# A change to a kernel

A Trainium2 kernel in raw Bass. Each change is traced through the code before it is run; then its result is given, and at the end why.

## The inputs

From the reference program:

~~~python
kernel_name = 'mk_early_fusion_d2_tok_img1024_r4_c97f48'
~~~

The reference program's inputs, by name, type and shape:

~~~text
x: float32 [4, 1, 512, 256]
txt: float32 [4, 77, 256]
L0_tok_w_qkv: float32 [768, 256]
L0_tok_b_qkv: float32 [768]
L0_tok_w_out: float32 [256, 256]
L0_tok_b_out: float32 [256]
L0_attn_A_log: float32 [256, 16]
L0_attn_D_skip: float32 [256]
L0_attn_dt_proj_w: float32 [256, 64]
L0_attn_dt_proj_b: float32 [256]
L0_attn_x_proj_w: float32 [96, 256]
L0_ffn_router_w: float32 [256, 14]
L0_ffn_w1: float32 [14, 256, 512]
L0_ffn_b1: float32 [14, 512]
L0_ffn_w2: float32 [14, 512, 256]
L0_ffn_b2: float32 [14, 256]
L1_attn_Wq: float32 [256, 256]
L1_attn_bq: float32 [256]
L1_attn_Wk: float32 [256, 256]
L1_attn_bk: float32 [256]
L1_attn_Wv: float32 [256, 256]
L1_attn_bv: float32 [256]
L1_ffn_wg: float32 [256, 128]
L1_ffn_we: float32 [128, 256, 256]
~~~

## The kernel

This version passes the check below. Parts that the changes do not touch are left out, as marked.

~~~python
import concourse.bass as bass
from concourse import mybir
from contextlib import ExitStack
def fusion_kernel(nc, A, out):
    F32, BF16, FP16, U32 = mybir.dt.float32, mybir.dt.bfloat16, mybir.dt.float16, mybir.dt.uint32
    ALU, ACT, AX = mybir.AluOpType, mybir.ActivationFunctionType, mybir.AxisListType
    P = 128
    NB, S, D = 4, 512, 256
    TXT = 77
    L = S + TXT
    LP = L + 1
    KC = D // P
    QT = S // P
    NT = QT + 1
    H, HD = 16, D // 16
    HG = H // 4
    HR = 32
    NU = HG * QT
    SLOTS = 4
    NS = 16
    RANK = 64
    EPS = 1e-5
    LT = NT * P
# ... lines 24 to 29 left out
    DW = D + 1
# ... lines 31 to 33 left out
    NE1, FF = 14, 512
# ... lines 35 to 37 left out
    NF = NT * (NB - 1)
    PAIRS = [(t, min(t + 2, NF)) for t in range(0, NF, 2)] + [(t, t + 1) for t in range(NF, NB * NT)]
    NPF = (NF + 1) // 2
    ctx = ExitStack()
    with ctx:
        def sb(name, shape, dt=F32):
            return ctx.enter_context(nc.sbuf_tensor(name, shape, dt))
        def sem(name):
            return ctx.enter_context(nc.semaphore(name))
        def dram(name, shape, dt=F32):
            return nc.dram_tensor(name, shape, dt).ap()
        ps = ctx.enter_context(nc.psum_tensor("ps", [P, 8, 512], F32))
        Hs = sb("Hs", [P, NB * NT, D])
        ident = sb("ident", [P, P])
# ... lines 52 to 64 left out
        def eb(name, shape, dt=F32):
            return early.enter_context(nc.sbuf_tensor(name, shape, dt))
# ... lines 67 to 72 left out
        bo = eb("bo", [P, D])
# ... lines 74 to 82 left out
        xpw = eb("xpw", [P, KC, 96])
        dtw = eb("dtw", [RANK, D])
        dtb = eb("dtb", [P, KC])
        dskd = eb("dskd", [P, KC, P])
# ... lines 87 to 93 left out
        xn = eb("xn", [P, NT, D])
        uT = eb("uT", [P, KC, LP])
        xpo = eb("xpo", [96, LP])
# ... lines 97 to 102 stand in the diff
        bc = eb("bc", [P, SLOTS, 2, LP])
        dA = eb("dA", [P, 2, KC, LP])
        dBu = eb("dBu", [P, 2, KC, LP])
        hst = eb("hst", [P, 2, KC, LP])
        hC = eb("hC", [P, 3, KC, LP])
        yS = eb("yS", [P, KC, LP])
# ... lines 109 to 111 left out
        def lb(name, shape, dt=F32):
            return late.enter_context(nc.sbuf_tensor(name, shape, dt))
# ... lines 114 to 116 left out
        xa = lb("xa", [P, G, DW])
        xaT = lb("xaT", [P, 2, 2, KC, P])
        rw = lb("rw", [P, KC, NE1])
        tri = lb("tri", [P, P], BF16)
        onesm = lb("onesm", [P, P], BF16)
# ... lines 122 to 129 left out
        first = lb("first", [P, G])
        hot = lb("hot", [P, G, NE1], BF16)
        cntA = lb("cntA", [P, NE1, NF])
        cumA = lb("cumA", [P, NE1, NF])
        cntB = lb("cntB", [P, NE1, NT])
# ... lines 135 to 166 left out
        last = ExitStack()
        def tb(name, shape, dt=F32):
            return last.enter_context(nc.sbuf_tensor(name, shape, dt))
# ... lines 170 to 205 left out
        def qb(name, shape, dt=F32):
            return turn4.enter_context(nc.sbuf_tensor(name, shape, dt))
# ... lines 208 to 225 left out
        bc_dram = dram("bc_dram", [NB, 2 * NS, LP])
# ... lines 227 to 235 left out
        x_in = sem("x_in")
        out_done = sem("out_done")
        pool_init = sem("pool_init")
# ... lines 239 to 245 stand in the diff
        act_v = sem("act_v")
        pe_s = sem("pe_s")
        dve_max = sem("dve_max")
# ... lines 249 to 253 left out
        act_ot = sem("act_ot")
        pe_ot = sem("pe_ot")
        dve_rsum = sem("dve_rsum")
        dve_vals = sem("dve_vals")
        pe_vt = sem("pe_vt")
        act_vt = sem("act_vt")
# ... lines 260 to 267 left out
        act_ut = sem("act_ut")
# ... lines 269 to 271 left out
        bc_in = [sem(f"bc_in{k}") for k in range(SLOTS)]
        pe_dt = sem("pe_dt")
        act_sp = sem("act_sp")
        dve_delta = sem("dve_delta")
        dve_dtu = sem("dve_dtu")
        act_dA = sem("act_dA")
# ... lines 278 to 286 stand in the diff
        dve_h2 = sem("dve_h2")
        late_in = sem("late_in")
        w_in = sem("w_in")
# ... lines 290 to 296 left out
        act_xaT = sem("act_xaT")
# ... lines 298 to 300 left out
        pe_rank = sem("pe_rank")
        dve_slots = sem("dve_slots")
# ... lines 303 to 375 left out
        tail = ps[:, 5:8, :].rearrange("p b s -> p (b s)")
# ... lines 377 to 382 left out
        def gated(k):
            return hC[:, k % 3, :, :]
# ... lines 385 to 389 left out
        Y_ROUNDS = ((0, 2), (2, 4), (4, 5))
# ... lines 391 to 408 left out
        def score_banks(b, v):
            lo, hi = score_set(b, v)
# ... lines 411 to 416 left out
        def turned_banks(b, v):
            lo, hi = turned_set(b, v)
            return slice(lo, hi + 1)
        def turned_free(b, v):
            before = [n for n in range(max(0, v - 3), v) if turned_set(b, n) == turned_set(b, v)]
# ... lines 422 to 431 stand in the diff
            return range(min(NU, 16 * n // 9), min(NU, 16 * (n + 1) // 9))
        def pieces(lo, hi):
            cuts = [lo] + [x for x in (S, 2 * S) if lo < x < hi] + [hi]
            return list(zip(cuts[:-1], cuts[1:]))
        A = {n: a.bitcast(BF16) if n in ("tri", "onesm", "tri5") else a for n, a in A.items()}
        block = ctx.enter_context(nc.Block())
        @block.sync
        def _(q):
# ... lines 440 to 443 left out
            q.dma_start(ident[:, :], A["ident"]).then_inc(consts_in, 16)
# ... lines 445 to 447 left out
            q.dma_start(bo[:, :], bias_rows("bo")).then_inc(consts_in, 16)
            q.dma_start(xpw[:, :, :], A["xpwT"]).then_inc(consts_in, 16)
            q.dma_start(dtw[:, :], A["dtwT"]).then_inc(consts_in, 16)
            q.dma_start(dtb[:, :], A["dtb"]).then_inc(consts_in, 16)
            q.dma_start(dskd[:, :, :], A["dskd"]).then_inc(consts_in, 16)
# ... lines 453 to 455 left out
            for b in range(NB):
                q.dma_start(Hs[0:TXT, b * NT + QT, :], A["txt"][b]).then_inc(txt_in, 16)
            def load_x(b):
                q.wait_ge(pe_v, 2 * b)
                q.wait_ge(pe_q, 2 * HG * b)
                q.dma_start(xT[:, :, :], A["xT"][b]).then_inc(x_in, 16)
            def spread(b, n):
# ... lines 463 to 469 stand in the diff
            q.dma_start(xs_dram.rearrange("(j p) d -> p j d", p=P),
                        zeros[:, :].rearrange("p (o d) -> p o d", o=1).to_broadcast([P, MT, DW])).then_inc(zero_out, 16)
            q.dma_start(ys_dram.rearrange("(j p) d -> p j d", p=P),
                        zeros[:, 0:D].rearrange("p (o d) -> p o d", o=1).to_broadcast([P, G, D])).then_inc(zero_out, 16)
            q.dma_start(xs5_dram.rearrange("(j p) d -> p j d", p=P),
                        zeros[:, :].rearrange("p (o d) -> p o d", o=1).to_broadcast([P, NP2, DW])).then_inc(zero_out, 16)
            q.dma_start(ys5_dram.rearrange("(j p) d -> p j d", p=P),
                        zeros[:, 0:D].rearrange("p (o d) -> p o d", o=1).to_broadcast([P, 2 * G, D])).then_inc(zero_out, 16)
            for b in range(NB):
                q.wait_ge(act_xp, b + 1)
                q.dma_start(bc_dram[b], xpo[RANK:96, :]).then_inc(bc_out, 16)
                q.wait_ge(bc_out, 16 * (b + 1))
                if 0 < b < NB - 1:
                    q.wait_ge(dve_hC, NS * b)
# ... lines 484 to 487 left out
                if b == NB - 1:
                    q.wait_ge(dve_h1, 2 * NB)
                    for dst, name in ((rw[:, :, :], "rw"), (tri[:, :], "tri"), (onesm[:, :], "onesm"), (real[:, :], "real"),
                                      (iota1[:, :], "iota1"), (iota128[:, :], "iota128"), (ramp[:, :], "ramp"),
                                      (keep[:, :], "keep1"), (nottoken[:, :], "nottoken")):
                        q.dma_start(dst, A[name]).then_inc(late_in, 16)
                    q.dma_start(home[:, :], A["home1"]).then_inc(late_in, 16)
# ... lines 495 to 501 stand in the diff
                        steps = NS - SLOTS
                        for e in range(NE1 * (n - SLOTS) // steps, NE1 * (n - SLOTS + 1) // steps):
                            q.dma_start(W2[:, e:e + 1, :, :], A["w2"][:, e:e + 1]).then_inc(w_in, 16)
            q.dma_start(b2r[:, :, :].rearrange("p e d -> p (e d)"),
                        A["b2"].rearrange("(o e) d -> o (e d)", o=1).to_broadcast([P, NE1 * D])).then_inc(b2_in, 16)
            q.wait_ge(dve_te0, 1)
            q.wait_ge(dve_slots, 2)
# ... lines 509 to 536 left out
            for dst, name in ((w4[:, :, :], "w4T"), (bqk4[:, :], "bqk4"), (mask4[:, :], "mask4")):
                q.dma_start(dst, A[name]).then_inc(w4_in, 16)
# ... lines 539 to 545 left out
            for dst, name in ((wg[:, :, :], "wg"), (tri5[:, :, :], "tri5"), (home5[:, :], "home5"), (nottoken5[:, :], "nottoken"),
                              (iota5[:, :], "iota5")):
                q.dma_start(dst, A[name]).then_inc(last_in, 16)
# ... lines 549 to 585 left out
        def _(pe):
# ... lines 587 to 639 left out
            def scores(b, u, g):
# ... lines 641 to 648 left out
                elif b == 1 and v == 2 * QT + 1:
                    pe.wait_ge(dve_vals, 2)
# ... lines 651 to 678 left out
            def turn_tokens(b, room):
# ... lines 680 to 682 left out
                for c in range(KC):
                    for i in range(NT):
                        at = c * LT + P * i
                        m = nc.tensor.transpose(room[:, at:at + P], xn[:, i, P * c:P * (c + 1)], ident[:, :])
                m.then_inc(pe_ut, 1)
            def project_x(b, room):
                pe.wait_ge(act_ut, b + 1)
# ... lines 690 to 693 left out
            def project_dt_part(b, room, c):
                pe.wait_ge(act_xp, b + 1)
                for lo, hi in pieces(c * LP, (c + 1) * LP):
                    m = nc.tensor.matmul(room[:, lo:hi], dtw[:, P * c:P * (c + 1)], xpo[0:RANK, lo - c * LP:hi - c * LP], start=True, stop=True)
                if c == KC - 1:
                    m.then_inc(pe_dt, 1)
            def project_dt(b, room):
# ... lines 701 to 710 stand in the diff
                project(b, 0, 1)
                pe.wait_ge(consts_in, 16 * N_CONSTS)
# ... lines 713 to 741 left out
            def weighted(b, n):
# ... lines 743 to 748 left out
                elif j == 0:
                    pe.wait_ge(act_ot, HG * b + hg)
                for hh in range(4):
# ... lines 752 to 765 stand in the diff
                    for i in range(QT):
                        m = nc.tensor.transpose(ps[:, i, P * hg:P * (hg + 1)], OT[:, hg, P * i:P * (i + 1)], ident[:, :])
                if HG - 1 in hgs:
                    m.then_inc(pe_ot, 1)
            def turn_values(b, half):
                pe.wait_ge(dve_vals, 2 * b + half + 1)
                for i in range(2):
                    for c in range(KC):
                        at = P * (KC * i + c)
                        m = nc.tensor.transpose(ps[:, half, at:at + P], vals[:, 2 * half + i, P * c:P * (c + 1)], ident[:, :])
                m.then_inc(pe_vt, 1)
            def project_out(b, half):
                pe.wait_ge(act_vt, 2 * b + half + 1)
                for i in range(2):
                    for c in range(KC):
# ... lines 781 to 794 stand in the diff
                    pe.wait_ge(y_odd, 8 * NS * (b + 1))
                if b < NB - 2:
                    if r == 0:
# ... lines 798 to 812 stand in the diff
            def first_back():
                for u in range(NU):
# ... lines 815 to 874 left out
            def back_ahead(eb, cb):
# ... lines 876 to 890 left out
                room = low if eb == NB - 1 else tail
                turn_tokens(eb, room)
# ... lines 893 to 928 stand in the diff
                    pe.wait_ge(late_in, 16 * N_LATE)
                if p >= NPF:
                    pe.wait_ge(dve_xaT, p + 1 - NPF)
                else:
                    pe.wait_ge(act_xaT, p + 1)
                for t in range(*PAIRS[p]):
                    for c in range(KC):
                        m = nc.tensor.matmul(ps[:, 2, NE1 * t:NE1 * (t + 1)], xaT[:, p % 2, t - PAIRS[p][0], c, :], rw[:, c, :],
                                             start=(c == 0), stop=(c == KC - 1))
                m.then_inc(pe_lg, 1)
            def route_rank(part):
                tiles = slice(NF, G) if part else slice(0, NF)
                width = NE1 * (tiles.stop - tiles.start)
                pe.wait_ge(dve_hot, part + 1)
# ... lines 943 to 950 stand in the diff
                    if p > NPF:
                        route_logits(p - 1)
                route_logits(len(PAIRS) - 1)
# ... lines 954 to 1009 left out
            def rank(b, banks, part):
# ... lines 1011 to 1015 left out
                def earlier():
                    return hsum[:, (b - 1) % 2, :, :].rearrange("p k e -> p (k e)")
                for t in range(2 * part, min(2 * part + 2, NT)):
                    dst = ps[:, banks[part], D * (t % 2):D * (t % 2 + 1)]
# ... lines 1020 to 1031 left out
            def causal():
                def turned(b):
                    for i in range(NT):
                        pe.wait_ge(act_xn4, NT * b + i + 1)
                        for c in range(KC):
                            dst = ps[:, c, P * i:P * (i + 1)] if i < QT else ps[:, 2, P * c:P * (c + 1)]
# ... lines 1038 to 1060 left out
                def attend(b):
                    last = b == NB - 1
# ... lines 1063 to 1185 left out
        def _(act):
# ... lines 1187 to 1190 left out
            def take_v(b, half):
                act.wait_ge(pe_v, 2 * b + half + 1)
                nc.scalar.activation(Vh[:, 2 * half:2 * half + 2, :, 0:HD].rearrange("p i h d -> p (i h) d"),
                                     ps[:, v_bank(b), :].rearrange("p (h d) -> p h d", d=HD), ACT.Copy).then_inc(act_v, 1)
            def standard_deviations(b):
# ... lines 1196 to 1198 left out
                nc.scalar.activation(rstd[:, :], rstd[:, :], ACT.Exp, scale=-0.5).then_inc(act_std, 1)
# ... lines 1200 to 1204 left out
            def take_u(b, room):
                act.wait_ge(pe_ut, b + 1)
                nc.scalar.activation(uT[:, :, :], room[:, 0:KC * LT].rearrange("p (c t) -> p c t", c=KC)[:, :, 0:LP], ACT.Copy).then_inc(act_ut, 1)
            def take_x(b, room):
                act.wait_ge(pe_xp, b + 1)
                nc.scalar.activation(xpo[:, :], room[0:96, 0:LP], ACT.Copy).then_inc(act_xp, 1)
            def softplus(b, room):
                act.wait_ge(pe_dt, b + 1)
# ... lines 1213 to 1218 left out
                nc.scalar.activation(sp[:, :, :], sp[:, :, :], ACT.Exp, scale=-1.0).then_inc(act_sp, 1)
                act.wait_ge(act_sp, 3 * b + 2)
                nc.scalar.activation(sp[:, :, :], sp[:, :, :], ACT.Ln, bias=1.0).then_inc(act_sp, 1)
            def decay(b, n):
# ... lines 1223 to 1225 left out
                if k >= 2:
                    act.wait_ge(dve_scan, k - 1)
                nc.scalar.activation(dA[:, k % 2, 0, :], delta[:, 0, :], ACT.Exp, scale=acol[:, n:n + 1])
                nc.scalar.activation(dA[:, k % 2, 1, 1:LP], delta[:, 1, 1:LP], ACT.Exp, scale=acol[:, NS + n:NS + n + 1]).then_inc(act_dA, 1)
            def exps(b, n):
# ... lines 1231 to 1233 left out
                for g in range(2):
                    act.wait_ge(pe_st, 2 * k + g + 1)
                    nc.scalar.activation(Ph[:, n % 2, 2 * g:2 * g + 2, :], ps[:, turned_banks(b, 2 * n + g), :], ACT.Exp, scale=float(HD) ** -0.5).then_inc(act_p, 1)
            def take_o(b, hg):
                act.wait_ge(pe_pv, NU * b + QT * (hg + 1))
                nc.scalar.activation(OT[:, hg, :], ps[:, 4, :], ACT.Copy).then_inc(act_ot, 1)
            def take_vals(b, half):
                act.wait_ge(pe_vt, 2 * b + half + 1)
                nc.scalar.activation(valsT[:, half, :, :, :].rearrange("p i c t -> p (i c t)"), ps[:, half, :],
                                     ACT.Copy).then_inc(act_vt, 1)
            def begin_sum(b):
                if b:
                    act.wait_ge(pe_yt, y_count(b - 1, 2))
# ... lines 1247 to 1255 stand in the diff
                    take_q(0, hg, 1)
                take_v(0, 0)
                take_v(0, 1)
# ... lines 1259 to 1288 left out
            def back_ahead(eb, cb):
# ... lines 1290 to 1321 left out
                    if n == 14:
                        take_x(eb, room)
                softplus(eb, room)
# ... lines 1325 to 1343 stand in the diff
                nc.scalar.activation(lrstd[:, tiles], lrstd[:, tiles], ACT.Ln).then_inc(ln_std, 1)
                act.wait_ge(ln_std, 2 * (base + b) + 1)
                nc.scalar.activation(lrstd[:, tiles], lrstd[:, tiles], ACT.Exp, scale=-0.5).then_inc(ln_std, 1)
            def route_rows(p):
                act.wait_ge(ln_done, (PAIRS[p][1] - 1) // NT + 1)
                for t in range(*PAIRS[p]):
                    v = nc.scalar.activation(xa[:, t, 0:D], Hs[:, t, :], ACT.Identity, bias=lbias[:, t:t + 1], scale=lrstd[:, t:t + 1])
                v.then_inc(act_xa, 1)
            def route_turned(p):
                act.wait_ge(pe_xaT, p + 1)
# ... lines 1354 to 1360 stand in the diff
                    route_rows(p)
                act.wait_ge(dve_ex, 2)
                nc.scalar.activation(lg[:, :, :], lg[:, :, :], ACT.Exp).then_inc(act_ex, 1)
                def turned(j, u, first):
                    act.wait_ge(pe_xg, j + 1)
                    if not first:
                        act.wait_ge(pe_up, j - 1)
                    nc.scalar.activation(xgT[:, u, :, :], ps[:, u, 0:D].rearrange("p (c t) -> p c t", c=KC), ACT.Copy).then_inc(act_xg, 1)
# ... lines 1369 to 1392 left out
            def deviations(b):
# ... lines 1394 to 1397 left out
                nc.scalar.activation(lrstd5[:, tiles], lrstd5[:, tiles], ACT.Exp, scale=-0.5).then_inc(act_std5, 1)
            def rows5(t):
                act.wait_ge(dve_ln5, t // NT + 1)
                nc.scalar.activation(xa5[:, t, 0:D], Hs[:, t, :], ACT.Identity, bias=lbias5[:, t:t + 1],
                                     scale=lrstd5[:, t:t + 1]).then_inc(act_xa5, 1)
            def turned5(t, bank):
# ... lines 1404 to 1406 left out
                nc.scalar.activation(xaT5[:, t % 2, :, :].rearrange("p c t -> p (c t)"), ps[:, bank, 0:D], ACT.Copy).then_inc(act_xaT5, 1)
# ... lines 1408 to 1414 left out
            def causal():
# ... lines 1416 to 1418 left out
                def rows(b, i):
                    if i == 0:
                        act.wait_ge(ln_done, NB + b + 1)
                    nc.scalar.activation(xn4[:, i, :], Hs[:, NT * b + i, :], ACT.Identity, bias=lbias[:, NT * b + i:NT * b + i + 1],
                                         scale=lrstd[:, NT * b + i:NT * b + i + 1]).then_inc(act_xn4, 1)
# ... lines 1424 to 1428 left out
                def attend(b):
                    last = b == NB - 1
# ... lines 1431 to 1463 left out
            def two_experts():
# ... lines 1465 to 1475 left out
                for j in range(NP2):
# ... lines 1477 to 1479 left out
                    nc.scalar.activation(xgT5[:, j % 2, :, :], ps[:, j % 2, 0:D].rearrange("p (c t) -> p c t", c=KC), ACT.Copy).then_inc(act_xg5, 1)
            act.preload_act_table_set("natural_log_exp_and_others")
            act.wait_ge(bqk_in, 16)
            act.wait_ge(pool_init, 6)
            take_q(0, 0, 0)
            take_q(0, 0, 1)
# ... lines 1486 to 1492 stand in the diff
            for b in range(1, NB - 1):
                front(b + 1, b)
# ... lines 1495 to 1500 left out
        def _(pool):
            nc.gpsimd.memset(Hs[:, :, :].rearrange("p (b i) d -> p b i d", i=NT)[:, :, QT, :], 0.0).then_inc(pool_init, 1)
# ... lines 1503 to 1508 left out
            def add_state(b, n):
                k = NS * b + n
                y, landed = ((yS, y_even), (yodd, y_odd))[n % 2]
                if n == 0:
                    pool.wait_ge(act_ys, b + 1)
                elif n == 1 and b:
                    pool.wait_ge(pe_yt, y_count(b - 1, 2))
                if b or n >= 2:
                    pool.wait_ge(landed, 8 * NS * b + 16 * (n // 2))
                pool.wait_ge(dve_hC, k + 1)
                if n == 1:
                    nc.gpsimd.dma_start(y[:, :, :], gated(k)).then_inc(landed, 16)
                else:
                    nc.gpsimd.dma_start(y[:, :, :], gated(k), accum_op=ALU.add).then_inc(landed, 16)
# ... lines 1523 to 1526 left out
            nc.gpsimd.tensor_copy(xa[:, :, D:DW].rearrange("p g o -> p (g o)"), home[:, :]).then_inc(pool_home, 1)
            pool.wait_ge(zero_out, 64)
            pool.wait_ge(pool_home, 1)
            for part, tiles in enumerate((range(NF), range(NF, G))):
                pool.wait_ge(act_xa, len(PAIRS) if part else NPF)
                pool.wait_ge(dve_slots, part + 1)
# ... lines 1533 to 1571 left out
        def _(dve):
# ... lines 1573 to 1603 left out
            def input_size(b):
                dve.wait_ge(dve_delta, b + 1)
                nc.vector.tensor_tensor(dtu[:, :, :], delta[:, :, :], uT[:, :, :], ALU.mult).then_inc(dve_dtu, 1)
            def drive(b, n):
# ... lines 1608 to 1610 left out
                dve.wait_ge(bc_in[k % SLOTS], 16 * (k // SLOTS + 1))
                if k >= 2:
                    dve.wait_ge(dve_scan, k - 1)
                nc.vector.tensor_tensor(dBu[:, k % 2, :, :], dtu[:, :, :], bc[:, k % SLOTS, 0:1, :].to_broadcast([P, KC, LP]),
                                        ALU.mult).then_inc(dve_dBu, 1)
            def recurrence(b, n):
# ... lines 1617 to 1633 stand in the diff
                dve.wait_ge(pe_ot, b + 1)
                def acc(half):
# ... lines 1636 to 1638 left out
                for half in range(2):
                    dve.wait_ge(dve_rsum, 2 * b + half + 1)
                    nc.vector.tensor_tensor(vals[:, 2 * half:2 * half + 2, :].rearrange("p i (h d) -> p i h d", d=HD), acc(half)[:, :, :, 0:HD],
                                            rsum[:, half, :, :, :].to_broadcast([P, 2, H, HD]), ALU.mult).then_inc(dve_vals, 1)
            def residual(b):
                for half in range(2):
                    dve.wait_ge(pe_o, 2 * b + half + 1)
                    at = b * NT + 2 * half
                    nc.vector.tensor_tensor(Hs[:, at:at + 2, :], ps[:, (2, 0)[half], :].rearrange("p (i d) -> p i d", i=2),
                                            bo[:, :].rearrange("p (o d) -> p o d", o=1).to_broadcast([P, 2, D]), ALU.add).then_inc(dve_h1, 1)
            def add_y(b, r):
                dve.wait_ge(pe_yt, y_count(b, r))
                at = b * NT
# ... lines 1652 to 1669 stand in the diff
            def unit_maxima(b, u):
                maxima(b, u, 0)
# ... lines 1672 to 1736 left out
            def last_scan():
                b = NB - 1
                for n in range(NS):
# ... lines 1740 to 1759 stand in the diff
            n3 = [0]
            def link3(ins):
                n3[0] += 1
                ins.then_inc(c3, 1)
                dve.wait_ge(c3, n3[0])
# ... lines 1765 to 1780 left out
            def route_choice(part):
# ... lines 1782 to 1788 left out
                dve.wait_ge(pe_lg, len(PAIRS) if part else NPF)
# ... lines 1790 to 1792 left out
                link3(nc.vector.tensor_tensor(pos[:, tiles, :], pos[:, tiles, :], order, ALU.mult))
                link3(nc.vector.tensor_reduce(first[:, tiles], pos[:, tiles, :], AX.X, ALU.max))
                link3(nc.vector.tensor_tensor(first[:, tiles], first[:, tiles], nottoken[:, tiles], ALU.add))
                nc.vector.tensor_tensor(hot[:, tiles, :], order, per_tile(first), ALU.is_equal).then_inc(dve_hot, 1)
                nc.vector.tensor_tensor(lg[:, tiles, :], lg[:, tiles, :], per_tile(slotf), ALU.subtract).then_inc(dve_ex, 1)
            def place(tiles, cum, part):
# ... lines 1799 to 1805 stand in the diff
                link3(nc.vector.tensor_reduce(slotf[:, tiles], pos[:, tiles, :], AX.X, ALU.add))
                nc.vector.tensor_tensor(slots[:, tiles], slotf[:, tiles], nottoken[:, tiles], ALU.add).then_inc(dve_slots, 1)
            def tiles_of(counts, out):
                steps = [P, NE1, G]
                link3(nc.vector.tensor_tensor(big[:, :, 0:G], counts.to_broadcast(steps),
                                              iota128[:, :].rearrange("p (o g) -> p o g", o=1).to_broadcast(steps), ALU.is_gt))
                link3(nc.vector.tensor_reduce(out[:, :], big[:, :, 0:G], AX.X, ALU.add))
            def ended(ends, out):
                pairs = [P, MT, NE1]
                which = big[:, :, :].rearrange("p a b -> p (a b)").rearrange("p (m e) -> p m e", e=NE1)
                link3(nc.vector.tensor_tensor(which, ends[:, :].rearrange("p (o e) -> p o e", o=1).to_broadcast(pairs),
                                              ramp[:, :].rearrange("p (m o) -> p m o", o=1).to_broadcast(pairs), ALU.is_le))
                link3(nc.vector.tensor_reduce(out[:, :], which, AX.X, ALU.add))
            def by_expert(v, n):
                return v[:, :].rearrange("p (e o) -> p e o", o=1).to_broadcast([P, NE1, n])
            def route_places():
# ... lines 1822 to 1828 stand in the diff
                tiles_of(cumA[:, :, NF - 1:NF], ntile)
                link3(nc.vector.tensor_tensor_scan(tend[:, :], ones1[:, :], ntile[:, :], 0.0, ALU.mult, ALU.add))
                link3(nc.vector.tensor_tensor(toff[:, :], tend[:, :], ntile[:, :], ALU.subtract))
                link3(nc.vector.tensor_scalar(toff[:, :], toff[:, :], float(P), None, ALU.mult))
                link3(nc.vector.tensor_tensor(cumA[:, :, :], cumA[:, :, :], cntA[:, :, :], ALU.subtract))
# ... lines 1834 to 1842 left out
            def route_turned(p):
                dve.wait_ge(pe_xaT, p + 1)
                dve.wait_ge(pe_lg, p - 1)
                nc.vector.tensor_copy(xaT[:, p % 2, 0, :, :].rearrange("p c t -> p (c t)"), ps[:, p % 2, 0:D]).then_inc(dve_xaT, 1)
            def route_last_places():
# ... lines 1848 to 1854 stand in the diff
                tiles_of(total[:, :].rearrange("p (e o) -> p e o", o=1), more)
                link3(nc.vector.tensor_tensor(more[:, :], more[:, :], ntile[:, :], ALU.subtract))
                link3(nc.vector.tensor_tensor_scan(tend3[:, :], ones1[:, :], more[:, :], tend[:, NE1 - 1:NE1], ALU.mult, ALU.add))
                link3(nc.vector.tensor_tensor(jump[:, :], tend3[:, :], more[:, :], ALU.subtract))
# ... lines 1859 to 1874 left out
            def merged_stats(t):
                dve.wait_ge(dve_h3, t + 1)
                nc.vector.bn_stats(lst[:, t, :], Hs[:, t, :]).then_inc(ln_chain, 1)
# ... lines 1878 to 1963 left out
            def first_rows(b, banks, part):
# ... lines 1965 to 1969 left out
                for t in tiles:
                    for k in range(2):
                        ins = nc.vector.tensor_tensor_reduce(out=junk[:, t, k, :], in0=hot5[:, NT * b + t, k, :],
                                                             in1=ps[:, banks[part], D * (t % 2) + NE2 * k:D * (t % 2) + NE2 * (k + 1)],
                                                             scale=1.0, scalar=0.0, op0=ALU.mult, op1=ALU.add,
# ... lines 1975 to 1986 left out
            def second_counts(b, taken):
                for t in range(NT):
                    ins = nc.vector.tensor_tensor_reduce(out=junk[:, t, 2, :], in0=hot5[:, NT * b + t, 1, :], in1=taken,
                                                         scale=1.0, scalar=0.0, op0=ALU.mult, op1=ALU.add,
# ... lines 1991 to 2087 left out
            def two_experts():
# ... lines 2089 to 2116 left out
                nc.vector.tensor_tensor(w5[:, :, :], best[:, :, :], best[:, :, 0:1].to_broadcast([P, G, 2]), ALU.subtract).then_inc(dve_ex5, 1)
# ... lines 2118 to 2135 left out
                for b in range(NB):
                    dve.wait_ge(yg_in[b], 16 + 16)
                    for k in range(2):
                        for t in range(NT * b, NT * (b + 1)):
                            if k:
                                dve.wait_ge(dve_h5, 2 * NT * b + t - NT * b + 1)
                            nc.vector.scalar_tensor_tensor(out=Hs[:, t, :], in0=yg5[:, b, k, t - NT * b, :], scalar=w5[:, t, k:k + 1],
                                                           in1=Hs[:, t, :], op0=ALU.mult, op1=ALU.add).then_inc(dve_h5, 1)
# ... lines 2144 to 2155 stand in the diff
            for b in range(1, NB - 1):
                front(b + 1, b)
                back_ahead(b + 1, b)
# ... lines 2159 to 2162 left out
def layouts(x, txt, L0_tok_w_qkv, L0_tok_b_qkv, L0_tok_w_out, L0_tok_b_out, L0_attn_A_log, L0_attn_D_skip,
# ... lines 2164 to 2185 left out
    def rows(v):
        return np.tile(np.asarray(v, np.float32), (128, 1))
    dskd = np.zeros((128, 2, 128), np.float32)
# ... lines 2189 to 2241 left out
~~~

## The check

Each version is built for the chip and then run in the instruction-level simulator with its race detector on. The run must end, and the outputs must be finite and agree with the reference within bounds. A version can fail by a data race, a semaphore race, a deadlock, NaN or inf, wrong values, a read of memory that it has not written, or a refusal by the build. The simulator fills memory that was never written with NaN and refuses most reads of bytes that still belong to an earlier tile.

## Change 1, to the kernel above

~~~diff
--- before.py
+++ after.py
@@ -97,6 +97,7 @@
         xb = eb("xb", [P, KC, LP])
         sp = eb("sp", [P, KC, LP])
         eb("room", [P, 632])
+        cT = eb("cT", [P, NT, 2 * NS])
         acol = eb("acol", [P, KC * NS])
         delta = eb("delta", [P, KC, LP])
         dtu = eb("dtu", [P, KC, LP])
@@ -239,7 +240,6 @@
         act_acol = sem("act_acol")
         dve_init = sem("dve_init")
         pe_bo = sem("pe_bo")
-        dve_bo = sem("dve_bo")
         pe_q = sem("pe_q")
         act_q = sem("act_q")
         pe_v = sem("pe_v")
@@ -278,9 +278,10 @@
         dve_dBu = sem("dve_dBu")
         dve_scan = sem("dve_scan")
         dve_hC = sem("dve_hC")
-        pe_y = sem("pe_y")
+        pe_h = sem("pe_h")
+        act_g = sem("act_g")
+        pe_gs = sem("pe_gs")
         act_ys = sem("act_ys")
-        pe_skip = sem("pe_skip")
         y_even = sem("y_even")
         y_odd = sem("y_odd")
         pe_yt = sem("pe_yt")
@@ -422,10 +423,19 @@
             return 2 * NU * b + before[-1] + 1 if before else None
         def last_maxima(b, v):
             return max(n for n in range(2 * NU) if score_set(b, n) == turned_set(b, v)) + 1
-        def y_bank(b, r):
-            return (3, 4, 3)[r] if b == NB - 2 else 7
-        def y_size(b):
-            return 1 if b == NB - 1 else len(Y_ROUNDS)
+        def y_bank(b):
+            return 1 if b == NB - 2 else 7
+        def rows_of(i):
+            return P if i < QT else LP - S
+        ROWS_AT = {1: 0, 2: 1, 3: 2, 4: 3, 6: 4, 9: 5, 10: 6, 11: 7}
+        Y_AT = (3, 4, 5)
+        CHOICE = 14
+        def turned_state(q):
+            return ps[:, 3 + q % 2, :]
+        def scaled_state(q):
+            return bc[:, q % SLOTS, 1, 0:S]
+        def rank_banks(part):
+            return (3, 4) if part else (0, 1)
         def y_count(b, r):
             return len(Y_ROUNDS) * b + r + 1
         def units_ahead(n):
@@ -463,7 +473,11 @@
                 k = NS * b + n
                 if k >= SLOTS:
                     q.wait_ge(dve_dBu, k - SLOTS + 1)
-                    q.wait_ge(dve_hC, k - SLOTS + 1)
+                    q.wait_ge(dve_hC, min(k - SLOTS + 1, NS * (NB - 1)))
+                if b == NB - 1:
+                    q.dma_start(bc[:, k % SLOTS, 0, :],
+                                bc_dram[b, 2 * n:2 * n + 1].to_broadcast([P, LP])).then_inc(bc_in[k % SLOTS], 16)
+                    return
                 q.dma_start(bc[:, k % SLOTS, :, :].rearrange("p w t -> p (w t)"),
                             bc_dram[b, 2 * n:2 * n + 2].rearrange("(o w) t -> o (w t)", o=1).to_broadcast([P, 2 * LP])).then_inc(bc_in[k % SLOTS], 16)
             load_x(1)
@@ -495,7 +509,7 @@
                 for n in range(SLOTS, NS):
                     spread(b, n)
                     if b == NB - 1 and n == SLOTS:
-                        q.wait_ge(pe_y, 1)
+                        q.wait_ge(pe_gs, len(Y_ROUNDS))
                         q.wait_ge(dve_dtu, NB)
                         q.dma_start(b1c[:, :, :], A["b1c"]).then_inc(w_in, 16)
                     if b == NB - 1:
@@ -701,10 +715,17 @@
                 for c in range(KC):
                     project_dt_part(b, room, c)
             def skip(b):
-                for c in range(KC):
-                    for lo, hi in pieces(c * LP, (c + 1) * LP):
-                        nc.tensor.matmul(tail[:, lo:hi], dskd[:, c, :], uT[:, c, lo - c * LP:hi - c * LP],
-                                         start=(lo % S == 0 or lo == S), stop=False, skip_group_check=True)
+                for i in range(NT):
+                    for c in range(KC):
+                        nc.tensor.matmul(tail[0:rows_of(i), D * i + P * c:D * i + P * (c + 1)], uT[:, c, P * i:P * i + rows_of(i)], dskd[:, c, :],
+                                         start=(i % 2 == 0 and c == 0), stop=False, skip_group_check=True)
+            def turn_gates(b):
+                pe.wait_ge(act_ut, b + 1)
+                pe.wait_ge(act_ot, HG * (b + 1))
+                for i in range(NT):
+                    for c in range(KC):
+                        nc.tensor.matmul(ps[0:rows_of(i), 4, 2 * NS * i:2 * NS * (i + 1)], uT[:, c, P * i:P * i + rows_of(i)], xpw[:, c, RANK:96],
+                                             start=(c == 0), stop=(c == KC - 1))
             def first_front():
                 b = 0
                 project(b, 0, 0)
@@ -752,14 +773,27 @@
                     m = nc.tensor.matmul(ps[HR * hh:HR * (hh + 1), 4, :], Vh[:, j, 4 * hg + hh, :], Ph[:, n % 2, hh, :],
                                          start=(j == 0), stop=(j == QT - 1))
                 m.then_inc(pe_pv, 1)
-            def add_state(b, n):
-                k = NS * b + n
-                pe.wait_ge(dve_hC, k + 1)
-                state = gated(k).rearrange("p c t -> p (c t)")
-                for lo, hi in pieces(0, KC * LP):
-                    m = nc.tensor.matmul(tail[:, lo:hi], ident[:, :], state[:, lo:hi], start=False, stop=(n == NS - 1),
-                                         skip_group_check=True)
-                m.then_inc(pe_y, 1)
+            def turn_state(b, q):
+                k = NS * b + q // len(Y_ROUNDS)
+                pe.wait_ge(dve_scan, k + 1)
+                if q == 0:
+                    pe.wait_ge(dve_vals, 2 * NB)
+                elif q == 1:
+                    pe.wait_ge(act_ys, NB)
+                else:
+                    pe.wait_ge(act_g, q - 1)
+                first, last = Y_ROUNDS[q % len(Y_ROUNDS)]
+                for i in range(first, last):
+                    for c in range(KC):
+                        at = D * (i - first) + P * c
+                        m = nc.tensor.transpose(turned_state(q)[0:rows_of(i), at:at + P], hst[:, k % 2, c, P * i:P * i + rows_of(i)], ident[:, :])
+                m.then_inc(pe_h, 1)
+            def add_scaled(q):
+                pe.wait_ge(act_g, q + 1)
+                first, last = Y_ROUNDS[q % len(Y_ROUNDS)]
+                rows = rows_of(last - 1)
+                nc.tensor.matmul(tail[0:rows, D * first:D * last], ident[0:rows, 0:rows], scaled_state(q)[0:rows, 0:D * (last - first)],
+                                 start=False, stop=(q >= len(Y_ROUNDS) * (NS - 1)), skip_group_check=True).then_inc(pe_gs, 1)
             def turn_heads(b, hgs):
                 for hg in hgs:
                     pe.wait_ge(act_ot, HG * b + hg + 1)
@@ -781,14 +815,6 @@
                         m = nc.tensor.matmul(ps[:, (2, 0)[half], D * i:D * (i + 1)], valsT[:, half, i, c, :], wo[:, c, :],
                                              start=(c == 0), stop=(c == KC - 1))
                 m.then_inc(pe_o, 1)
-            def turn_y(b):
-                pe.wait_ge(act_ys, NB)
-                for i in range(NT):
-                    rows = P if i < QT else LP - S
-                    for c in range(KC):
-                        at = D * i + P * c
-                        m = nc.tensor.transpose(tail[0:rows, at:at + P], yS[:, c, P * i:P * i + rows], ident[:, :])
-                m.then_inc(pe_yt, 1)
             def turn_both(b, r):
                 if r == 0:
                     pe.wait_ge(y_even, 8 * NS * (b + 1))
@@ -798,15 +824,17 @@
                         pe.wait_ge(act_q, 2 * (HG * (b + 2) + QG))
                     else:
                         pe.wait_ge(dve_h2, y_count(b, r - 1))
-                elif r == 2:
-                    pe.wait_ge(dve_h2, y_count(b, 0))
+                elif r == 0:
+                    pe.wait_ge(act_vt, 2 * NB)
+                else:
+                    pe.wait_ge(dve_h2, y_count(b, r - 1))
                 first, last = Y_ROUNDS[r]
                 for i in range(first, last):
                     rows = P if i < QT else LP - S
                     tokens = slice(P * i, P * i + rows)
                     for c in range(KC):
                         at = D * (i - first) + P * c
-                        dst = ps[0:rows, y_bank(b, r), at:at + P]
+                        dst = ps[0:rows, y_bank(b), at:at + P]
                         nc.tensor.matmul(dst, yS[:, c, tokens], ident[:, :], start=True, stop=False)
                         m = nc.tensor.matmul(dst, yodd[:, c, tokens], ident[:, :], start=False, stop=True)
                 m.then_inc(pe_yt, 1)
@@ -893,36 +921,42 @@
                 if eb < NB - 1:
                     project(eb + 1, QG, 1)
                 project_x(eb, room)
+                if eb == NB - 1:
+                    turn_gates(eb)
                 project_dt(eb, room)
                 if eb < NB - 1:
                     project_v(eb + 1, 0)
             def last_scan():
                 b = NB - 1
                 skip(b)
-                for r in range(len(Y_ROUNDS)):
-                    turn_both(b - 1, r)
+                rounds = len(Y_ROUNDS)
                 for n in range(NS):
-                    if 0 <= n - 1 < NPF:
-                        route_turn(n - 1)
-                    if 0 <= n - 2 < NPF:
-                        route_logits(n - 2)
-                    if n == 11:
+                    for q in range(rounds * n, rounds * (n + 1)):
+                        turn_state(b, q)
+                        if q >= 2:
+                            add_scaled(q - 2)
+                    if n in Y_AT:
+                        turn_both(b - 1, Y_AT.index(n))
+                    if n - 1 in ROWS_AT:
+                        route_turn(ROWS_AT[n - 1])
+                    if n - 2 in ROWS_AT:
+                        route_logits(ROWS_AT[n - 2])
+                    if n == CHOICE:
                         route_rank(0)
-                    if n >= 2:
-                        add_state(b, n - 2)
-                add_state(b, NS - 2)
-                add_state(b, NS - 1)
-                turn_y(b)
+                add_scaled(rounds * NS - 2)
+                add_scaled(rounds * NS - 1)
             def route_turn(p):
                 pe.wait_ge(act_xa, p + 1)
                 if p >= NPF + 2:
                     pe.wait_ge(dve_xaT, p - 1 - NPF)
-                elif p >= 2:
-                    pe.wait_ge(act_xaT, p - 1)
+                elif p >= NPF:
+                    pe.wait_ge(dve_slots, 1)
+                elif p:
+                    pe.wait_ge(act_xaT, p)
                 for t in range(*PAIRS[p]):
                     for c in range(KC):
                         at = D * (t - PAIRS[p][0]) + P * c
-                        m = nc.tensor.transpose(ps[:, p % 2, at:at + P], xa[:, t, P * c:P * (c + 1)], ident[:, :])
+                        m = nc.tensor.transpose(ps[:, p % 2 if p >= NPF else 0, at:at + P], xa[:, t, P * c:P * (c + 1)], ident[:, :])
                 m.then_inc(pe_xaT, 1)
             def route_logits(p):
                 if p == 0:
@@ -943,8 +977,9 @@
                 if part:
                     pe.wait_ge(dve_slots, 1)
                 chosen = hot[:, tiles, :].rearrange("p g e -> p (g e)")
-                nc.tensor.matmul(ps[:, 3, 0:width], tri[:, :], chosen, start=True, stop=True)
-                nc.tensor.matmul(ps[:, 4, 0:width], onesm[:, :], chosen, start=True, stop=True).then_inc(pe_rank, 1)
+                earlier, all_rows = rank_banks(part)
+                nc.tensor.matmul(ps[:, earlier, 0:width], tri[:, :], chosen, start=True, stop=True)
+                nc.tensor.matmul(ps[:, all_rows, 0:width], onesm[:, :], chosen, start=True, stop=True).then_inc(pe_rank, 1)
             def one_expert():
                 for p in range(NPF, len(PAIRS)):
                     route_turn(p)
@@ -1247,9 +1282,24 @@
                 for c in range(KC):
                     v = nc.scalar.activation(yS[:, c, :], uT[:, c, :], ACT.Copy, scale=dsk[:, c:c + 1])
                 v.then_inc(act_ys, 1)
-            def take_y(b):
-                act.wait_ge(pe_y, NS)
-                nc.scalar.activation(yS[:, :, :].rearrange("p c t -> p (c t)"), tail[:, 0:KC * LP], ACT.Copy).then_inc(act_ys, 1)
+            def take_gates():
+                act.wait_ge(pe_dt, NB)
+                nc.scalar.activation(cT[:, 0:QT, :], ps[:, 4, 0:2 * NS * QT].rearrange("p (i k) -> p i k", k=2 * NS), ACT.Copy)
+                nc.scalar.activation(cT[0:rows_of(QT), QT, :], ps[0:rows_of(QT), 4, 2 * NS * QT:2 * NS * NT], ACT.Copy).then_inc(act_ys, 1)
+            def scale_state(q):
+                n = q // len(Y_ROUNDS)
+                act.wait_ge(pe_h, q + 1)
+                if q == 0:
+                    act.wait_ge(act_ys, NB)
+                    act.wait_ge(dve_hC, NS * (NB - 1))
+                elif q >= SLOTS:
+                    act.wait_ge(pe_gs, q - SLOTS + 1)
+                first, last = Y_ROUNDS[q % len(Y_ROUNDS)]
+                for i in range(first, last):
+                    rows, at = rows_of(i), D * (i - first)
+                    v = nc.scalar.activation(scaled_state(q)[0:rows, at:at + D], turned_state(q)[0:rows, at:at + D], ACT.Copy,
+                                             scale=cT[0:rows, i, 2 * n + 1:2 * n + 2])
+                v.then_inc(act_g, 1)
             def first_front():
                 for hg in range(1, HG):
                     take_q(0, hg, 0)
@@ -1325,19 +1375,25 @@
                 if eb < NB - 1:
                     take_v(eb + 1, 0)
                 else:
+                    take_gates()
                     decay(eb, 0)
             def last_scan():
                 b = NB - 1
+                rounds = len(Y_ROUNDS)
                 for n in range(NS):
                     if n + 1 < NS:
                         decay(b, n + 1)
-                    if n == 3:
+                    if n:
+                        for r in range(rounds):
+                            scale_state(rounds * (n - 1) + r)
+                    if n == Y_AT[-1] + 2:
                         route_deviations(b - 1)
-                    if n < NPF:
-                        route_rows(n)
-                    if 0 <= n - 1 < NPF:
-                        route_turned(n - 1)
-                take_y(b)
+                    if n in ROWS_AT:
+                        route_rows(ROWS_AT[n])
+                    if n - 1 in ROWS_AT:
+                        route_turned(ROWS_AT[n - 1])
+                for r in range(rounds):
+                    scale_state(rounds * (NS - 1) + r)
             def route_deviations(b, base=0):
                 tiles = slice(NT * b, NT * (b + 1))
                 act.wait_ge(ln_stats, base + b + 1)
@@ -1354,7 +1410,7 @@
                 if p >= 2:
                     act.wait_ge(pe_lg, p - 1)
                 n = PAIRS[p][1] - PAIRS[p][0]
-                nc.scalar.activation(xaT[:, p % 2, 0:n, :, :].rearrange("p m c t -> p (m c t)"), ps[:, p % 2, 0:D * n], ACT.Copy).then_inc(act_xaT, 1)
+                nc.scalar.activation(xaT[:, p % 2, 0:n, :, :].rearrange("p m c t -> p (m c t)"), ps[:, 0, 0:D * n], ACT.Copy).then_inc(act_xaT, 1)
             def one_expert():
                 route_deviations(NB - 1)
                 for p in range(NPF, len(PAIRS)):
@@ -1486,7 +1542,7 @@
             act.wait_ge(consts_in, 16 * N_CONSTS)
             nc.scalar.activation(acol[:, :], alog[:, :], ACT.Exp).then_inc(act_acol, 1)
             first_front()
-            act.wait_ge(dve_init, 1)
+            act.wait_ge(dve_init, 2)
             first_back()
             first_chain()
             back_ahead(1, 0)
@@ -1617,17 +1673,17 @@
                 k = NS * b + n
                 dve.wait_ge(dve_dBu, k + 1)
                 dve.wait_ge(act_dA, k + 1)
-                if k >= 2:
+                if k >= NS * (NB - 1) + 2:
+                    dve.wait_ge(pe_h, len(Y_ROUNDS) * (n - 1))
+                elif k >= 2:
                     dve.wait_ge(dve_hC, k - 1)
                 nc.vector.tensor_tensor_scan(hst[:, k % 2, :, :].rearrange("p c t -> p (c t)"), dA[:, k % 2, :, :].rearrange("p c t -> p (c t)"),
                                              dBu[:, k % 2, :, :].rearrange("p c t -> p (c t)"), 0.0, ALU.mult, ALU.add).then_inc(dve_scan, 1)
             def output_gate(b, n):
                 k = NS * b + n
                 dve.wait_ge(dve_scan, k + 1)
-                if 3 <= k < NS * (NB - 1) + 3:
+                if k >= 3:
                     dve.wait_ge((y_even, y_odd)[(k - 3) % 2], 16 * ((k - 3) // 2 + 1))
-                elif k >= 3:
-                    dve.wait_ge(pe_y, n - 2)
                 nc.vector.tensor_tensor(gated(k), hst[:, k % 2, :, :], bc[:, k % SLOTS, 1:2, :].to_broadcast([P, KC, LP]),
                                         ALU.mult).then_inc(dve_hC, 1)
             def values(b):
@@ -1652,18 +1708,18 @@
                 first, last = Y_ROUNDS[r]
                 if last <= QT:
                     into = Hs[:, at + first:at + last, :].rearrange("p i d -> p (i d)")
-                    nc.vector.tensor_tensor(into, into, ps[:, y_bank(b, r), 0:D * (last - first)], ALU.add).then_inc(dve_h2, 1)
+                    nc.vector.tensor_tensor(into, into, ps[:, y_bank(b), 0:D * (last - first)], ALU.add).then_inc(dve_h2, 1)
                 else:
-                    nc.vector.tensor_tensor(Hs[0:TXT, at + QT, :], Hs[0:TXT, at + QT, :], ps[0:TXT, y_bank(b, r), 0:D], ALU.add).then_inc(dve_h2, 1)
+                    nc.vector.tensor_tensor(Hs[0:TXT, at + QT, :], Hs[0:TXT, at + QT, :], ps[0:TXT, y_bank(b), 0:D], ALU.add).then_inc(dve_h2, 1)
             def add_last_y():
                 b = NB - 1
-                dve.wait_ge(pe_yt, y_count(b, 0))
+                dve.wait_ge(pe_gs, len(Y_ROUNDS) * NS)
                 at = b * NT
                 nc.vector.tensor_tensor(Hs[:, at:at + QT, :].rearrange("p i d -> p (i d)"), Hs[:, at:at + QT, :].rearrange("p i d -> p (i d)"),
                                         tail[:, 0:QT * D], ALU.add)
                 nc.vector.tensor_tensor(Hs[0:TXT, at + QT, :], Hs[0:TXT, at + QT, :], tail[0:TXT, QT * D:NT * D], ALU.add).then_inc(dve_h2, 1)
             def y_stats(b):
-                dve.wait_ge(dve_h2, y_count(b, y_size(b) - 1))
+                dve.wait_ge(dve_h2, y_count(b, 0) if b == NB - 1 else y_count(b, len(Y_ROUNDS) - 1))
                 nc.vector.memset(tick2[:, :], 0.0)
                 for i in range(NT):
                     nc.vector.bn_stats(lst[:, NT * b + i, :], Hs[:, NT * b + i, :]).then_inc(ln_chain, 1)
@@ -1740,20 +1796,15 @@
                     if n + 1 < NS:
                         drive(b, n + 1)
                     recurrence(b, n)
-                    if n == 4:
+                    if n == Y_AT[-1] + 3:
                         route_scales(b - 1)
-                    if n:
-                        output_gate(b, n - 1)
-                    if n == 1:
-                        add_y(b - 1, 0)
-                        add_y(b - 1, 1)
-                    if n == 2:
-                        add_y(b - 1, 2)
+                    if n - 1 in Y_AT:
+                        add_y(b - 1, Y_AT.index(n - 1))
+                    if n - 1 == Y_AT[-1]:
                         y_stats(b - 1)
                         route_variances(b - 1)
-                    if n == 10:
+                    if n == CHOICE:
                         route_choice(0)
-                output_gate(b, NS - 1)
                 route_places()
                 add_last_y()
                 y_stats(b)
@@ -1799,7 +1850,7 @@
                 n = tiles.stop - tiles.start
                 dve.wait_ge(dve_hot, part + 1)
                 link3(nc.vector.tensor_tensor(pos[:, tiles, :], cum[:, :, :].rearrange("p e g -> p g e"),
-                                              ps[:, 3, 0:NE1 * n].rearrange("p (g e) -> p g e", e=NE1), ALU.add))
+                                              ps[:, rank_banks(part)[0], 0:NE1 * n].rearrange("p (g e) -> p g e", e=NE1), ALU.add))
             def store_places(tiles):
                 dve.wait_ge(dve_ex, 2 if tiles.start else 1)
                 link3(nc.vector.tensor_tensor(pos[:, tiles, :], pos[:, tiles, :], hot[:, tiles, :], ALU.mult))
@@ -1822,7 +1873,7 @@
                 tiles = slice(0, NF)
                 dve.wait_ge(pe_rank, 1)
                 nc.vector.memset(ones1[:, :], 1.0)
-                link3(nc.vector.tensor_copy(cntA[:, :, :], ps[:, 4, 0:NE1 * NF].rearrange("p (g e) -> p e g", e=NE1)))
+                link3(nc.vector.tensor_copy(cntA[:, :, :], ps[:, rank_banks(0)[1], 0:NE1 * NF].rearrange("p (g e) -> p e g", e=NE1)))
                 link3(nc.vector.tensor_tensor_scan(cumA[:, :, :].rearrange("p e g -> p (e g)"), keep[:, 0:NE1 * NF],
                                                    cntA[:, :, :].rearrange("p e g -> p (e g)"), 0.0, ALU.mult, ALU.add))
                 nc.vector.tensor_copy(sofar[:, :], cumA[:, :, NF - 1])
@@ -1848,7 +1899,7 @@
                 tiles = slice(NF, G)
                 some = [P, NT, NE1]
                 dve.wait_ge(pe_rank, 2)
-                link3(nc.vector.tensor_copy(cntB[:, :, :], ps[:, 4, 0:NE1 * NT].rearrange("p (g e) -> p e g", e=NE1)))
+                link3(nc.vector.tensor_copy(cntB[:, :, :], ps[:, rank_banks(1)[1], 0:NE1 * NT].rearrange("p (g e) -> p e g", e=NE1)))
                 link3(nc.vector.tensor_tensor_scan(cumB[:, :, :].rearrange("p e g -> p (e g)"), keep[:, NE1 * NF:],
                                                    cntB[:, :, :].rearrange("p e g -> p (e g)"), 0.0, ALU.mult, ALU.add))
                 link3(nc.vector.tensor_tensor(total[:, :], sofar[:, :], cumB[:, :, NT - 1], ALU.add))
@@ -2144,12 +2195,12 @@
             dve.wait_ge(pool_init, 6)
             dve.wait_ge(consts_in, 16 * N_CONSTS)
             dve.wait_ge(pe_bo, 1)
-            nc.vector.tensor_tensor(bo[:, :], bo[:, :], ps[:, 7, 0:D], ALU.add).then_inc(dve_bo, 1)
+            nc.vector.tensor_tensor(bo[:, :], bo[:, :], ps[:, 7, 0:D], ALU.add).then_inc(dve_init, 1)
             first_front()
             dve.wait_ge(act_acol, 1)
             nc.vector.tensor_scalar(acol[:, :], acol[:, :], -1.0, None, ALU.mult).then_inc(dve_init, 1)
             dve.wait_ge(txt_in, 16 * NB)
-            dve.wait_ge(dve_bo, 1)
+            dve.wait_ge(dve_init, 1)
             first_back()
             first_chain()
             back_ahead(1, 0)
~~~

### Trace

1. Hunks in order.
- `cT` [P,5,32] added to early SBUF after `room`.
- Semaphore `dve_bo` removed, its increment merged into `dve_init`; `pe_y` and `pe_skip` removed; `pe_h`, `act_g`, `pe_gs` added.
- `y_bank(b)` becomes 1 for batch 2, else 7. `ROWS_AT`, `Y_AT`, `CHOICE`, `turned_state` (banks 3 and 4), `scaled_state` (`bc` half 1) and `rank_banks` added.
- `spread`: the last batch loads half 0 only, and its `dve_hC` wait is capped at 48.
- The `b1c` load waits `pe_gs` 3 instead of `pe_y` 1.
- PE: `skip` now has tokens on partitions; `turn_gates` uses bank 4; `turn_state` and `add_scaled` replace `add_state` and `turn_y`; `turn_both` moves to bank 1 at n = 3, 4, 5; `route_turn` uses bank 0 for p below NPF; `route_rank` uses `rank_banks`.
- ACT: `take_gates` and `scale_state` replace `take_y`; `last_scan` is reordered.
- DVE: the scan waits `pe_h`, last-batch gating is gone, `add_last_y` waits `pe_gs` 48, rank banks change, `dve_init` waits change.

2. `dve_init`. The `bo` add increments it to 1 and the `acol` multiply to 2, both on DVE in program order. ACT waits 2 and DVE waits 1 for `bo`. The value 1 can come only from the `bo` add, since `acol` follows it on the same strict FIFO queue. Closed.

3. `skip`. LP = 512 + 77 + 1 = 590, so `rows_of(4)` = 78. `tail` columns 256·i put i = 0,1 in bank 5, i = 2,3 in bank 6 and i = 4 in bank 7. `start=(i % 2 == 0 and c == 0)` is true once per bank. Is anything in the bank left accumulating on stale bits? The Trainium skill's PSUM page says the first matmul clears the bits of the whole bank over the quadrants it writes. The first writer of banks 5 and 6 has 128 rows, and bank 7 has only the 78-row tile, so later columns overwrite and set their bits, after which `add_scaled` adds. Its widths are 512, 512 and 256, one bank each. Closed.

4. `turn_gates` and `cT`. Output is [rows,32] at columns 32·i of bank 4, groups one after another, so a later `start` leaves finished data alone. `take_o` also reads bank 4, and `pe.wait_ge(act_ot, HG * (b + 1))` = 16 covers it. `bc_dram` row 2n feeds `drive` and row 2n+1 is the gate, so column `2 * n + 1` of `cT` is the right one. `act_ys` gets 3 from `begin_sum` and 1 from `take_gates`, meeting NB = 4. `scale_state` reads `cT` only in the rows `take_gates` writes: 128 for i < 4 and 78 for i = 4. Closed.

5. Overlay. Could late tensors cover `cT` or `xpw` while they are read? The placement of the early and late stacks is in lines left out, so this stays open.

6. `scaled_state`. It writes `bc[:, q % SLOTS, 1, 0:S]`. Batch 2's last gate reads end at `dve_hC` 48, awaited at q = 0, and the last batch's DMA fills half 0 only. From q = 4, `act.wait_ge(pe_gs, q - SLOTS + 1)` frees the slot. Closed.

7. `hst`. Scan n writes slot n%2, last read by the turns of n−2, whose third increment makes `pe_h` 3(n−1). `dve.wait_ge(pe_h, len(Y_ROUNDS) * (n - 1))` matches: 3 for n = 2 and 42 for n = 15. For n = 0 and 1 the waits are `dve_hC` 47 and 48. Closed.

8. Queue orders in `last_scan`: can PE and ACT block each other? First trip. PE n = 0: `turn_state(0)` waits `dve_scan` 49; `turn_state(1)` waits `act_ys` 4; `turn_state(2)` waits `act_g` 1. ACT n = 0 issues `decay(3,1)` only. ACT n = 1 issues `decay(3,2)` (wait `dve_scan` 49), then `scale_state(0)`, `(1)`, `(2)`. `scale_state(0)` needs `pe_h` 1, already given, so `act_g` reaches 1 and PE proceeds. `scale_state(2)` brings `act_g` to 3, then `route_rows(0)` raises `act_xa` to 1.

9. Second trip. PE n = 1: q = 3 waits `act_g` 2, q = 4 waits 3, q = 5 waits 4. `act_g` 4 is `scale_state(3)`, in ACT n = 2, which needs `pe_h` 4, given by q = 3. `n - 1` = 0 is not in `ROWS_AT`, so PE has no route work here. ACT n = 2 runs `decay(3,3)`, then `scale_state(3)`, `(4)`, `(5)`, taking `act_g` to 6. Their `pe_h` needs, 4 to 6, come from PE n = 1.

10. Third trip. ACT n = 2 continues with `if n in ROWS_AT: route_rows(ROWS_AT[n])`, which is `route_rows(1)`, then `if n - 1 in ROWS_AT: route_turned(ROWS_AT[n - 1])`. Here n−1 = 1 maps to p = 0, and `route_turned(0)` begins `act.wait_ge(pe_xaT, p + 1)`, so ACT waits for `pe_xaT` 1.

PE n = 2 runs q = 6, 7, 8 before any route call. `turn_state(6)` waits `act_g` 5, `turn_state(7)` waits 6, and `turn_state(8)` waits `pe.wait_ge(act_g, q - 1)` = 7. Only then does the loop end and `route_turn(ROWS_AT[n - 1])`, that is `route_turn(0)`, issue; it alone gives the first `pe_xaT`.

11. Who supplies `act_g` 7? Each `scale_state` increments once, at `v.then_inc(act_g, 1)`, so 7 needs `scale_state(6)`. ACT issues it in n = 3, where `rounds * (n - 1) + r` = 6 at r = 0, after `route_turned(0)`. PE therefore waits for ACT's n = 3 while ACT's n = 2 waits for a PE instruction behind that wait. Could the PE wait be passed by reordering? The Trainium skill's TensorE page says matmuls stay in program order and only weight loads are pulled ahead, and a transpose is a matmul. ACT is strict FIFO. `add_scaled(6)`, issued between `turn_state(8)` and `route_turn(0)`, needs `act_g` 7 too. The cycle does not depend on timing.

12. Remaining places. `turn_both` in bank 1 follows softplus's reads, because PE has passed `dve_scan` 49, which depends on ACT's later `decay`. `add_y(2, 0)` on DVE comes at n = 4 and is never reached. NF = 15 gives NPF = 8, and `ROWS_AT` covers p = 0 to 7 once each. The rank banks 0 and 1 at n = 14 follow the last `add_y`, at n = 6.

13. Weighing. The overlay of step 5 is only possible and rests on unseen lines. The cycle of step 11 is certain on every schedule: PE stands at `act_g` 7, ACT at `pe_xaT` 1, and DVE soon after at `pe_h` 9 in `recurrence(3, 4)`. The forecast is a deadlock in the third trip of the last scan.

Verdict before the run: it deadlocks (chance of passing: 3 in 100).

### Result

The version deadlocked.

~~~text
DeadlockException: Deadlock detected!
simulate(): machine quiescent with 24 timeline(s) still parked — deadlock:
  core 0 I-2365: parked on SemWait { wait: SyncWait { sync_type: semaphore, id: 153, ant_name: Some("act_g"), wait_mode: sem_ge_imm, wait_value: Some(7), wait_reg: None }, receive_overhead_ns: 29 }
  core 0 I-287: parked on SemWait { wait: SyncWait { sync_type: semaphore, id: 149, ant_name: Some("dve_dBu"), wait_mode: sem_ge_imm, wait_value: Some(55), wait_reg: None }, receive_overhead_ns: 0 }
  core 0 I-5540: parked on SemWait { wait: SyncWait { sync_type: semaphore, id: 168, ant_name: Some("pe_xaT"), wait_mode: sem_ge_imm, wait_value: Some(1), wait_reg: None }, receive_overhead_ns: 8 }
[cut]
~~~

## Trying a fix

Step 11 found this cycle: I-2365, parked on `act_g` 7, is the PE's `turn_state(8)`; I-5540, parked on `pe_xaT` 1, is ACT's `route_turned(0)`; `dve_dBu` 55 is a dependent wait. `route_turned` must follow the next trip's `scale_state` calls.

~~~diff
--- before.py
+++ after.py
@@ -1391,6 +1391,6 @@
                     if n in ROWS_AT:
                         route_rows(ROWS_AT[n])
-                    if n - 1 in ROWS_AT:
-                        route_turned(ROWS_AT[n - 1])
+                    if n - 2 in ROWS_AT:
+                        route_turned(ROWS_AT[n - 2])
                 for r in range(rounds):
                     scale_state(rounds * (NS - 1) + r)
~~~

ACT now issues `scale_state(6)` before `route_turned(0)`, so `act_g` 7 releases the PE to give `pe_xaT` 1; the same holds for every pair. The last `route_turned(7)` falls at n = 13, and `route_logits(7)` on the PE still precedes `route_choice(0)` at n = 14. Bank 0 and `xaT` keep their waits. The remaining risk is the unseen overlay of `cT` and left-out waits, which the deadlock may have hidden. Chance of passing: 80 in 100.

The patched version passed the check.

The run confirms that `route_turned` two trips after `route_rows` breaks the cycle, and no second fault showed; the patched version was not run on a chip. The patch cures the fault and gives up one trip of lead between ACT's copy and `route_logits`. "must follow the next trip's `scale_state` calls" is too strong: `route_turn` ahead of the `turn_state` loop would break the cycle too. No other printed place needs mending.

## Why change 1 failed

The deciding rule comes from the code's waits: each queue's instructions follow in order, so a wait holds back all that stands behind it. The earlier passing kernel also had `route_turned`, but issued `route_turn` before `add_state`, which waited on `dve_hC`, not directly on an ACT semaphore.

A chip would hang too: the Trainium skill's page on debugging hangs names unsatisfiable semaphore waits as a cause (not run).

The trace in hindsight. Steps 10 and 11 decided it.

Step 13 is false in one place: "DVE soon after at `pe_h` 9 in `recurrence(3, 4)`". There k = 52, and `dve.wait_ge(act_dA, k + 1)` asks for 53 before the `pe_h` wait. ACT stopped in n = 2 after `decay(3,3)`, which makes `act_dA` 52, so DVE stands at `act_dA` 53.

Step 5 rested on left-out lines. The deadlock does not settle it; the patched version passes in the simulator with `cT` unaltered.

To carry over. When a change adds or moves a handshake between in-order queues, walk the queues together, trip by trip in a loop, and check that no wait stands ahead, on its own queue, of an instruction that its supplier needs, directly or through other queues, before it can supply that wait.
